# A change to a kernel

A Trainium2 kernel in raw Bass. Each change is traced through the code before it is run; then its result is given, and at the end why.

## The inputs

From the reference program:

~~~python
kernel_name = 'mk_gnn_resnorm_d2_gnn_r8_9a1a3d'
~~~

The reference program's inputs, by name, type and shape:

~~~text
x: float32 [3125, 1024]
src: int32 [50000]
dst: int32 [50000]
edge_weight: float32 [50000]
L0_gnn_W: float32 [1024, 1024]
L0_gnn_att_src: float32 [4, 256]
L0_gnn_att_dst: float32 [4, 256]
L0_gnn_bias: float32 [1024]
L1_gnn_W: float32 [1024, 1024]
L1_gnn_b: float32 [1024]
~~~

## The kernel

This version passes the check below. Parts that the changes do not touch are left out, as marked.

~~~python
from contextlib import ExitStack
import concourse.bass as bass
from concourse import mybir
P = 128
N = 3125
NT = -(-N // P)
NP = NT * P
D = 1024
KT = D // P
H = 4
C = D // H
E = 50000
EB = P
NB = -(-E // EB)
RING = 8
ITERS = -(-(NB + NT - 1) // RING)
VISITS = ITERS * RING
G = -(-VISITS // P)
VPAD = G * P
STEP = -(-VISITS // NT)
SPREAD = NT * STEP
AHEAD = 2
ROW1 = D + 4
NV = 10
BIG = float(2.0 ** 100)
SLOPE = 0.2
EPS = 1e-5
XP_BANKS = ((0, 1), (2, 3), (5, 6))
assert ITERS % 2 == 0 and SPREAD <= VPAD and VISITS + RING <= SPREAD and NT % 5 == 0
ALU = mybir.AluOpType
ACT = mybir.ActivationFunctionType
AX = mybir.AxisListType
F32 = mybir.dt.float32
BF16 = mybir.dt.bfloat16
I32 = mybir.dt.int32
class Tally:
    def __init__(self, sem):
        self.sem, self.n, self.off, self.start = sem, 0, 0, 0
    def inc(self, ins):
        ins.then_inc(self.sem, 1)
        self.n += 1
    def value(self):
        return self.off + self.n
    def enter(self, i, per):
        self.off, self.start, self.per = i * per, self.n, per
    def leave(self, count):
        assert self.n - self.start == self.per, (self.n - self.start, self.per)
        self.off, self.n = 0, self.start + count * self.per
class Tile:
    def __init__(self, turn, slot):
        self.turn, self.at = turn, turn * 2 + slot
    def __add__(self, n):
        return self.at + n
    def __sub__(self, n):
        return self.at - n
    def __mul__(self, n):
        return self.at * n
def gnn_kernel(nc, xT, x, src_blocks, dst_blocks, w_blocks, W0, att_src, att_dst, bias0, W1, bias1, out):
    ctx = ExitStack()
    with ctx:
        def sb(name, shape, dt=F32):
            return ctx.enter_context(nc.sbuf_tensor(name, shape, dt))
        def sem(name):
            return ctx.enter_context(nc.semaphore(name))
        xp_dram = nc.dram_tensor("xp_rows", [NP, D], F32, kind="Internal").ap()
        as_dram = nc.dram_tensor("source_scores", [NP, H], F32, kind="Internal").ap()
        rel_dram = nc.dram_tensor("relative_dst", [VPAD, EB], BF16, kind="Internal").ap()
        x1_dram = nc.dram_tensor("x1_rows", [NP, ROW1], F32, kind="Internal").ap()
        psum = ctx.enter_context(nc.psum_tensor("psum", [P, 8, 512], F32))
        bank = [psum[:, i, :] for i in range(8)]
        psum_flat = psum[:, :, :].rearrange("p b n -> p (b n)")
        def pair(b):
            return psum[:, 2 * b:2 * b + 2, :]
        sums = sb("sums", [P, NT * D])
        Wt = sb("Wt", [P, KT, D])
        rows = sb("rows", [P, RING * ROW1])
        vals = sb("vals", [P, SPREAD * NV])
        relT = sb("relT", [P, VPAD])
        srcT = sb("srcT", [P, VPAD], I32)
        hots = sb("hots", [P, 4, (1 + H) * P])
        iota_f = sb("iota_f", [P, EB])
        ident = sb("ident", [P, P])
        visit_no = sb("visit_no", [P, G])
        tab = sb("tab", [P, NT * 2 * H])
        nodesum = sb("nodesum", [P, NT * 3 * NV])
        tile_of = sb("tile_of", [1, VPAD], I32)
        fsrc = sb("fsrc", [P, NT])
        idx = sb("idx", [P, 2 * RING], I32)
        fdst = sb("fdst", [P, NT])
        zero1 = sb("zero1", [P, 1])
        valv = vals[:, :].rearrange("p (u k) -> p u k", k=NV)
        node_parts = nodesum[:, :].rearrange("p (j t k) -> p j t k", t=3, k=NV)
        nodev = node_parts[:, :, 0, :]
        tabv = tab[:, :].rearrange("p (j k) -> p j k", k=2 * H)
        def cut(tensor, at, n):
            return tensor[:, at:at + n]
        xT_flat = [cut(rows, b * D, D) for b in range(5)]
        xT_ring = [f.rearrange("p (k n) -> p k n", k=KT) for f in xT_flat]
        xp_stage = [cut(rows, (5 + b) * D, D) for b in range(2)]
        row_ring = [cut(rows, q * ROW1, ROW1) for q in range(RING)]
        x_in = [cut(rows, b * D, D) for b in range(2)]
        xp_in = [cut(rows, (2 + b) * D, D) for b in range(2)]
        mix = [cut(rows, (4 + b) * D, D) for b in range(2)]
        x1_out = [cut(rows, 6 * D + b * ROW1, ROW1) for b in range(2)]
        agg = [cut(rows, b * D, D) for b in range(2)]
        aggT = [cut(rows, (2 + b) * D, D).rearrange("p (k n) -> p k n", k=KT) for b in range(2)]
        x1_in = [cut(rows, (6 + b) * D, D) for b in range(2)]
        W_flat = Wt[:, :, :].rearrange("p k n -> p (k n)")
        parts_cols = SPREAD * 3 * NV // 2
        val_parts = W_flat[:, 0:parts_cols].bitcast(BF16)
        val_parts4 = val_parts.rearrange("p (u t k) -> p u t k", t=3, k=NV)
        bias_split = W_flat[0:1, 0:3 * D // 2].bitcast(BF16)
        bias_parts = W_flat[0:3, parts_cols:parts_cols + D // 2].bitcast(BF16)
        bias_row = W_flat[0:1, parts_cols + D // 2:parts_cols + D // 2 + D]
        left = W_flat[:, parts_cols + D // 2 + D:]
        val_rest = left[:, 0:RING * NV].rearrange("p (u k) -> p u k", k=NV)
        ones3 = left[0:3, RING * NV:RING * NV + P // 2].bitcast(BF16)
        hot_of = [hots[:, q, 0:P // 2].bitcast(BF16) for q in range(4)]
        hots_flat = hots[:, :, :].rearrange("p q c -> p (q c)")
        bias_at = hots_flat[:, 0:D]
        diag = [hots_flat[:, D + b * H * P:D + (b + 1) * H * P] for b in range(2)]
        spare = hots_flat[:, 2 * D:]
        r_self = spare[:, 0:NT * H]
# ... lines 124 to 130 left out
        def take(n):
            at = place[0]
            place[0] += n
            assert place[0] <= NT * D
            return cut(sums, at, n)
        def take3(a, b):
            return take(a * b).rearrange("p (a b) -> p a b", a=a)
        ad_flat = take(SPREAD * 2 * H)
        adT = ad_flat.rearrange("p (u k) -> p u k", k=2 * H)
        att = ad_flat[:, 0:2 * H * C].rearrange("p (h c) -> p h c", c=C)
        dump = ad_flat[:, 2 * H * C:2 * H * C + 4 * C]
        brk = take(2 * G * EB).rearrange("p (a g e) -> p a g e", a=2, g=G)
        lastT = take(VPAD)
        asT = take(2 * RING * H + VPAD * H)
        seg = take(2 * H * G * EB).rearrange("p (a h g e) -> p a h g e", a=2, h=H, g=G)
# ... lines 146 to 185 left out
        tabT = carry_flat[0:NT, 0:2 * H * P]
        chosen = rst_flat[0:NT, 0:VPAD]
        tile_row = rst_flat[0:1, VPAD:2 * VPAD]
        asT3 = asT.rearrange("p (u h) -> p u h", h=H)[:, 2 * RING:, :]
        seg_flat = seg.rearrange("p a h g e -> p (a h g e)")
        ends_i, ends_t, ends_f, endk = (seg_flat[:, n * 2 * NB:(n + 1) * 2 * NB] for n in range(4))
        ends_i, ends_t = ends_i.bitcast(I32), ends_t.bitcast(I32)
        span, ones_row = (seg_flat[:, n * NB:(n + 1) * NB] for n in (8, 9))
        ones_tiles = tip.rearrange("p a g h -> p (a g h)")[0:1, 0:NT]
# ... lines 195 to 204 left out
        def S(name):
            if name not in s:
                s[name] = sem(name)
            return s[name]
        for name in """vector_order vector_passed pool_order pool_passed consts ends_in W0_in att_in xT_in0 xT_in1 xT_in2 xT_in3 xT_in4
            xT_scored block_ends_ready block_ends_spread blocks_known blocks_in tiles_ready tiles_turned
            rel_clamped rel_stored rel_bc0 rel_bc1 rel_bc2 rel_bc3 rel_bc4 tile_row_ready tile_row_spread scores_turned chosen_ready visit_tab_done visit_tab_taken scratch_used score_rows_taken scores_in_columns scores_kept normal_ready sums_zero0 last_taken hotT_ready hotT_used
            spread_done spread_taken block_tips block_tips_turned tips_shifted tips_back wa_ready scores_out scores_stored
            edge_turned edge_taken src_index_ready xp_done xp_taken xp_copied xp_stored0 xp_stored1 W1_in
            index_copied scores_got0 scores_got1 source_scores_ready histo_ready histo_used histo_done histo_flags
            as_turned first_scan carry_turned carry_ready seeds_turned seg_ready seg_turned seg_taken exp_in exp_out
            weights_in0 sums_zero factors_in factors_out
            rows_in0 rows_in1 rows_in2 rows_in3 rows_in4 rows_in5 rows_in6 rows_in7
            rows_used0 rows_used1 hot_ready0 hot_ready1 scaled_v0 scaled_v1 scaled_a0 scaled_a1 sums_taken0 sums_taken1
            bias0_in bias1_in bias_cut bias_parts_in values_cut values_ready x_in0 x_in1 xp_in0 xp_in1 self_in self_out self_ready diag_ready mixed sums_mixed variance0 variance1
            deviation0 deviation1 x_free x1_ready x1_stored0 x1_stored1
            agg_ready agg_turned aggT_ready product_ready product_taken x1_free x1_in0 x1_in1 out_ready out_stored0 out_stored1
            dst_sq_in dst_sq_out sums_zero1""".split():
            S(name)
        v, a, pe, gp, sp = nc.vector, nc.scalar, nc.tensor, nc.gpsimd, nc.sync
        def by_tiles(eng, body):
            with eng.Fori(0, NT // 2) as i:
                body(Tile(i, 0), 0)
                body(Tile(i, 1), 1)
            body(NT - 1, 0)
        def turn_of(j, b):
            return (j - b) // 2 if isinstance(j, int) else j.turn
        def ahead(eng, body):
            with eng.Fori(0, (NT - 3) // 2) as i:
                body(Tile(i, 0), 0)
                body(Tile(i, 1), 1)
            body(NT - 3, 0)
        def by_visits(eng, body):
            with eng.Fori(0, ITERS) as i:
                for k in range(RING):
                    body(i, k)
        def by_steps(eng, body):
            with eng.Fori(0, NT // 5) as i:
                for b in range(5):
                    body(i, b)
        def load_xT(eng, slots):
            with eng.Fori(0, NT // 5) as i:
                for b in slots:
                    eng.wait_ge(s["xT_scored"], i * 5 + b + 1)
                    eng.dma_start(xT_flat[b], xT[bass.ds(i * (5 * P) + b * P, P), :]).then_inc(s[f"xT_in{b}"], 16)
        block = ctx.enter_context(nc.Block())
        @block.sync
        def _(eng):
            with nc.allow_non_contiguous_dma(reason="two words of each block"):
                eng.dma_start(ends_i[0:1, 0:NB], dst_blocks[0:NB, 0:1].rearrange("b e -> e b")).then_inc(s["ends_in"], 16)
                eng.dma_start(ends_i[0:1, NB:2 * NB],
                              dst_blocks[0:NB, EB - 1:EB].rearrange("b e -> e b")).then_inc(s["ends_in"], 16)
            eng.dma_start(Wt[:, :, :], W0.rearrange("(k p) n -> p k n", p=P)).then_inc(s["W0_in"], 16)
            eng.dma_start(att[:, 0:H, :], att_src.unsqueeze(0).broadcast_to([P, H, C])).then_inc(s["att_in"], 16)
            eng.dma_start(att[:, H:2 * H, :], att_dst.unsqueeze(0).broadcast_to([P, H, C])).then_inc(s["att_in"], 16)
            load_xT(eng, (0, 2, 4))
            eng.wait_ge(s["rel_clamped"], 1)
            eng.dma_start(rel_dram.rearrange("(g s) e -> s g e", g=G), rel_c).then_inc(s["rel_stored"], 16)
            eng.wait_ge(s["rel_stored"], 16)
            flat = rel_dram.rearrange("s e -> (s e)").unsqueeze(0)
            for b in range(5):
                eng.wait_ge(s["xT_scored"], NT + b + 1)
                eng.dma_start(xT_flat[b], xT[b * P:(b + 1) * P, :]).then_inc(s[f"xT_in{b}"], 16)
            def load_rel(i, b):
                eng.wait_ge(s["hotT_ready"], i * 5 + b + (2 if b == 0 else 1))
                eng.dma_start(rel_bc[b % 2], flat[:, bass.ds(i * (5 * STEP * P) + b * STEP * P, STEP * P)]
                              .broadcast_to([P, STEP * P])).then_inc(s[f"rel_bc{b}"], 16)
            with eng.Fori(0, NT // 5 - 1) as i:
                for b in range(5):
                    load_rel(i, b)
                    eng.wait_ge(s["xp_done"], i * 10 + 2 * b + 2)
                    eng.dma_start(xT_flat[b], xT[bass.ds(i * (5 * P) + (5 + b) * P, P), :]).then_inc(s[f"xT_in{b}"], 16)
            for b in range(5):
                load_rel(NT // 5 - 1, b)
            eng.wait_ge(s["xp_done"], 2 * NT)
            eng.dma_start(bias_row, bias0.unsqueeze(0)).then_inc(s["bias0_in"], 16)
            eng.wait_ge(s["bias_cut"], 1)
            for part in range(3):
                eng.dma_start(bias_parts[part:part + 1, :], bias_split[:, part * D:(part + 1) * D]) \
                    .then_inc(s["bias_parts_in"], 16)
            eng.wait_ge(s["rows_used0"], RING + VISITS)
            eng.wait_ge(s["hot_ready0"], VISITS + AHEAD)
            def load_xp(j, b):
                eng.wait_ge(s["mixed"], j + 1)
                eng.dma_start(xp_in[b], xp_dram[bass.ds(j * P, P), :]).then_inc(s[f"xp_in{b}"], 16)
            by_tiles(eng, load_xp)
            eng.wait_ge(s["mixed"], NT + 2)
            eng.wait_ge(s["values_cut"], ITERS + 1)
            eng.wait_ge(s["rows_used1"], 5 * RING)
            eng.dma_start(Wt[:, :, :], W1.rearrange("(k p) n -> p k n", p=P)).then_inc(s["W1_in"], 16)
            eng.wait_ge(s["rows_used1"], RING + VISITS)
            eng.wait_ge(s["hot_ready1"], VISITS + AHEAD)
            eng.dma_start(bias_at, bias1.unsqueeze(0).broadcast_to([P, D])).then_inc(s["bias1_in"], 16)
            def load_x1(j, b):
                eng.wait_ge(s["x1_free"], j + 1)
                eng.dma_start(x1_in[b], x1_dram[bass.ds(j * P, P), 0:D]).then_inc(s[f"x1_in{b}"], 16)
            by_tiles(eng, load_x1)
        @block.gpsimd
        def _(eng):
            order = Tally(s["pool_order"])
            def passed(sem, value):
                eng.wait_ge(sem, value)
                eng.sem_inc(s["pool_passed"], 1)
# ... lines 308 to 310 left out
            for g in range(G):
                off = bass.IndirectOffsetOnAxis(ap=block_i[:, g:g + 1], axis=0)
                for to, dram in ((dst_i, dst_blocks), (src_i, src_blocks), (w_f, w_blocks)):
                    gp.indirect_dma_start(to[:, g, :], None, dram, off).then_inc(s["blocks_in"], 16)
            eng.wait_ge(s["src_index_ready"], 1)
            eng.wait_ge(s["scores_stored"], 16)
            turns = ITERS // 2
            def gather_scores(half, i, first):
                if not first:
                    passed(s[f"scores_got{half}"], i * (16 * RING))
# ... lines 321 to 326 left out
                for q in range(RING):
                    at = half * RING + q
                    gp.indirect_dma_start(stage[half][:, q * H:(q + 1) * H], None, as_dram,
                                          bass.IndirectOffsetOnAxis(ap=idx[:, at:at + 1], axis=0)) \
                        .then_inc(s[f"scores_got{half}"], 16)
            gather_scores(0, 0, True)
            gather_scores(1, 0, True)
# ... lines 334 to 338 left out
            for half in range(2):
                eng.wait_ge(s[f"scores_got{half}"], 16 * RING * turns)
                at = turns * 2 * RING * H + half * RING * H
                gp.tensor_copy(asT[:, at:at + RING * H], stage[half]).then_inc(s["source_scores_ready"], 1)
            def cut_values(i):
                at = valv[:, bass.ds(i * RING, RING), :]
                parts = [val_parts4[:, bass.ds(i * RING, RING), t, :] for t in range(3)]
                for t in range(3):
                    order.inc(gp.tensor_copy(parts[t], at if t == 0 else val_rest))
                    passed(order.sem, order.value())
                    if t < 2:
                        order.inc(gp.tensor_tensor(val_rest, at if t == 0 else val_rest, parts[t], ALU.subtract))
                        passed(order.sem, order.value())
                eng.sem_inc(s["values_cut"], 1)
            def gather_rows(layer, table, width):
                def visits(i, k):
                    passed(s[f"rows_used{layer}"], i * RING + k + 2)
                    order.inc(gp.tensor_copy(idx[:, k:k + 2], srcT[:, bass.ds(i * RING + k, 2)]))
                    passed(order.sem, order.value())
                    for q in (k, k + 1):
                        gp.indirect_dma_start(row_ring[q][:, 0:width], None, table,
                                              bass.IndirectOffsetOnAxis(ap=idx[:, q:q + 1], axis=0)) \
                            .then_inc(s[f"rows_in{q}"], 16)
                def turn(i, cut_here):
                    for k in range(0, RING, 2):
                        visits(i, k)
                        if cut_here and k == 2:
                            cut_values(i + 1)
# ... lines 367 to 380 left out
            def store_x1(j, b):
                eng.wait_ge(s["x_free"], j + 3)
                gp.tensor_copy(sums[:, bass.ds(j * D, D)], zero1[:, :].broadcast_to([P, D])).then_inc(s["sums_zero1"], 1)
                eng.wait_ge(s["x1_ready"], j + 3)
                gp.dma_start(x1_dram[bass.ds(j * P, P), :], x1_out[b]).then_inc(s[f"x1_stored{b}"], 16)
# ... lines 386 to 389 left out
            def store_out(j, b):
                eng.wait_ge(s["out_ready"], j + 1)
                gp.dma_start(out[bass.ds(j * P, P), :], mix[b]).then_inc(s[f"out_stored{b}"], 16)
            with eng.Fori(0, NT // 2) as i:
                store_out(i * 2, 0)
                store_out(i * 2 + 1, 1)
            eng.wait_ge(s["out_ready"], NT)
            gp.dma_start(out[(NT - 1) * P:N, :], mix[0][0:N - (NT - 1) * P, :]).then_inc(s["out_stored0"], 16)
            eng.wait_ge(s["out_stored0"], 16 * (NT - NT // 2))
            eng.wait_ge(s["out_stored1"], 16 * (NT // 2))
        @block.tensor
        def _(eng):
# ... lines 402 to 421 left out
            for n, item in enumerate((src_f, rel_f, w_f, brk[:, 1])):
                for g in range(G):
                    ins = pe.transpose(bank[(0, 1, 3, 6)[n]][:, g * P:(g + 1) * P], item[:, g, :], ident[:, :])
                ins.then_inc(s["edge_taken"], 1)
            eng.wait_ge(s["wa_ready"], KT * 2 * H)
            eng.wait_ge(s["last_taken"], 1)
            with eng.Fori(0, NT // 5) as i:
# ... lines 429 to 474 left out
            pe.matmul(bank[4][:, 0:4 * NT], zeros, zeros[:, 0:4 * NT], start=False, stop=True,
                      skip_group_check=True).then_inc(s["histo_done"], 1)
            eng.wait_ge(s["xp_taken"], 4 + 2 * NT)
            for g in range(G):
# ... lines 479 to 502 left out
            def carry_rows(layer):
                def visit(i, k):
                    b = k % 2
                    eng.wait_ge(s[f"scaled_a{layer}"], i * RING + k + 1)
                    eng.wait_ge(s[f"sums_taken{layer}"], i * RING + k + 1)
                    eng.wait_ge(s[f"rows_in{k}"], i * 16 + 16 * ITERS * layer + 16)
                    if layer == 0:
                        for h in range(H):
                            pe.matmul(psum[:, 2 * b + h // 2, (h % 2) * C:(h % 2 + 1) * C],
                                      hots[:, k % 4, (1 + h) * P:(2 + h) * P], row_ring[k][:, h * C:(h + 1) * C],
                                      start=(h % 2 == 0), stop=True, skip_group_check=True)
                        if k == 0:
                            eng.wait_ge(s["values_cut"], i + 1)
                        ins = pe.matmul(bank[4 + b][:, 0:3 * NV], hot_of[k % 4],
                                        val_parts[:, bass.ds(i * (RING * 3 * NV) + k * 3 * NV, 3 * NV)], start=True,
                                        stop=True)
                    else:
                        for c in range(2):
                            ins = pe.matmul(psum[:, 2 * b + c, :], hots[:, k % 4, P:2 * P],
                                            row_ring[k][:, c * 512:(c + 1) * 512], start=True, stop=True)
                    ins.then_inc(s[f"rows_used{layer}"], 1)
                by_visits(eng, visit)
# ... lines 525 to 527 left out
            def self_loop(j, b):
                eng.wait_ge(s["diag_ready"], j + 1)
                eng.wait_ge(s[f"xp_in{b}"], turn_of(j, b) * 16 + 16)
                eng.wait_ge(s["sums_mixed"], j + 1)
                for c in range(2):
                    pe.matmul(psum[:, 2 * b + c, :], ones3, bias_parts[:, c * 512:(c + 1) * 512], start=True, stop=False,
                              skip_group_check=True)
                    for h in (2 * c, 2 * c + 1):
                        ins = pe.matmul(psum[:, 2 * b + c, (h % 2) * C:(h % 2 + 1) * C], diag[b][:, h * P:(h + 1) * P],
                                        xp_in[b][:, h * C:(h + 1) * C], start=False, stop=True, skip_group_check=True)
                ins.then_inc(s["mixed"], 1)
            by_tiles(eng, self_loop)
            carry_rows(1)
            eng.wait_ge(s["W1_in"], 16)
            eng.wait_ge(s["sums_taken1"], 2 + VISITS)
            def turn_sums(j, b):
                eng.wait_ge(s["agg_ready"], j + 1)
                if not (isinstance(j, int) and j == 0):
                    eng.wait_ge(s["aggT_ready"], j)
                for k in range(KT):
                    ins = pe.transpose(psum[:, 4 + k // 4, (k % 4) * P:(k % 4 + 1) * P], agg[b][:, k * P:(k + 1) * P],
                                       ident[:, :])
                ins.then_inc(s["agg_turned"], 1)
            def product(j, b):
                eng.wait_ge(s["aggT_ready"], j + 1)
                eng.wait_ge(s["product_taken"], j + 1)
                for c in range(2):
                    for k in range(KT):
                        ins = pe.matmul(psum[:, 2 * b + c, :], aggT[b][:, k, :], Wt[:, k, c * 512:(c + 1) * 512],
                                        start=(k == 0), stop=(k == KT - 1))
                ins.then_inc(s["product_ready"], 1)
            turn_sums(0, 0)
            turn_sums(1, 1)
            ahead(eng, lambda j, b: (product(j, b), turn_sums(j + 2, b)))
            product(NT - 2, 1)
            product(NT - 1, 0)
        @block.scalar
        def _(eng):
            load_xT(eng, (1, 3))
            eng.wait_ge(s["xT_scored"], 5 + NT)
            a.copy(score_rows[:, 3 * 512:], psum_flat[0:2 * H, 3 * 512:NP]).then_inc(s["score_rows_taken"], 1)
            eng.wait_ge(s["scores_out"], 1)
            with nc.allow_non_contiguous_dma(reason="four scores per node"):
                a.dma_start(as_dram.rearrange("(j p) h -> p j h", p=P), tabv[:, :, 0:H]).then_inc(s["scores_stored"], 16)
            eng.wait_ge(s["scores_turned"], 1)
            for c in range(2):
                ins = a.copy(tabT[:, c * 512:(c + 1) * 512], bank[c][0:NT, :])
            ins.then_inc(s["chosen_ready"], 1)
            for k in range(2 * H):
                eng.wait_ge(s["visit_tab_done"], k + 1)
                a.copy(visit_tab[:, :, k], bank[k][:, 0:SPREAD]).then_inc(s["visit_tab_taken"], 1)
            def take_xp(i, b, first):
                slot = b % 2
                if not (first and b < 2):
                    eng.wait_ge(s[f"xp_stored{slot}"], (i * 3 + b // 2) * 16 if slot == 0 else (i * 2 + b // 2) * 16)
                for c in range(2):
                    eng.wait_ge(s["xp_done"], i * 10 + b * 2 + c + 1)
                    a.copy(xp_stage[slot][:, c * 512:(c + 1) * 512], bank[XP_BANKS[b % 3][c]][:, :]).then_inc(s["xp_taken"], 1)
                eng.wait_ge(s["xp_taken"], 4 + i * 10 + b * 2 + 2)
                a.dma_start(xp_dram[bass.ds(i * (5 * P) + b * P, P), :], xp_stage[slot]).then_inc(s[f"xp_stored{slot}"], 16)
            for b in range(5):
                take_xp(0, b, True)
            with eng.Fori(0, NT // 5 - 1) as i:
                for b in range(5):
                    take_xp(i + 1, b, False)
            eng.wait_ge(s["spread_taken"], 1 + NT)
            eng.wait_ge(s["histo_done"], 1)
            a.copy(sums[:, late:], zero1[:, :].broadcast_to([P, NT * D - late]))
            eng.wait_ge(s["factors_in"], 1)
            a.activation(hist_f[:, 0:2 * NT], hist_f[:, 0:2 * NT], ACT.Sqrt).then_inc(s["factors_out"], 1)
# ... lines 598 to 600 left out
            eng.wait_ge(s["scratch_used"], 1)
            a.copy(sums[:, late // 2:late], zero1[:, :].broadcast_to([P, late - late // 2])).then_inc(s["sums_zero0"], 1)
            def scale0(i, k):
                eng.wait_ge(s["hot_ready0"], i * RING + k + 1)
                for h in range(H):
                    ins = a.activation(hots[:, k % 4, (1 + h) * P:(2 + h) * P], hot_of[k % 4], ACT.Copy,
                                       scale=vals[:, bass.ds(i * (RING * NV) + k * NV + h, 1)])
                ins.then_inc(s["scaled_a0"], 1)
# ... lines 609 to 617 left out
            def make_diag(j, b):
                eng.wait_ge(s["mixed"], j + 1)
                for h in range(H):
                    ins = a.activation(diag[b][:, h * P:(h + 1) * P], ident[:, :], ACT.Copy,
                                       scale=c_self[:, bass.ds(j * H + h, 1)])
                ins.then_inc(s["diag_ready"], 1)
            def deviate(layer):
                def one(j, b):
                    eng.wait_ge(s[f"variance{layer}"], j + 1)
                    a.activation(spread[b][:, 1:2], spread[b][:, 0:1], ACT.Sqrt).then_inc(s[f"deviation{layer}"], 1)
                return one
            def apply_norm(j, b):
                eng.wait_ge(s["normal_ready"], j + 1)
                a.activation(x1_out[b][:, 0:D], mix[b], ACT.Identity, bias=shifted[b], scale=spread[b][:, 0:1]) \
                    .then_inc(s["x1_ready"], 1)
            def load_x(j, b):
                eng.wait_ge(s["x_free"], j + 1)
                a.dma_start(x_in[b], x[bass.ds(j * P, P), :]).then_inc(s[f"x_in{b}"], 16)
            make_diag(0, 0)
            make_diag(1, 1)
            make_diag(2, 0)
            deviate(0)(0, 0)
            load_x(2, 0)
            with eng.Fori(0, NT // 2 - 1) as i:
                make_diag(i * 2 + 3, 1)
                deviate(0)(i * 2 + 1, 1)
                load_x(i * 2 + 3, 1)
                apply_norm(i * 2, 0)
                make_diag(i * 2 + 4, 0)
                deviate(0)(i * 2 + 2, 0)
                load_x(i * 2 + 4, 0)
                apply_norm(i * 2 + 1, 1)
            deviate(0)(NT - 2, 1)
            apply_norm(NT - 3, 0)
            deviate(0)(NT - 1, 0)
            apply_norm(NT - 2, 1)
            apply_norm(NT - 1, 0)
            def scale1(i, k):
                eng.wait_ge(s["hot_ready1"], i * RING + k + 1)
                eng.wait_ge(s[f"rows_in{k}"], i * 16 + 16 * ITERS + 16)
                ins = a.activation(hots[:, k % 4, P:2 * P], hots[:, k % 4, 0:P], ACT.Copy, scale=row_ring[k][:, D:D + 1])
                ins.then_inc(s["scaled_a1"], 1)
            by_visits(eng, scale1)
            def scale_sums(j, b):
                if not (isinstance(j, int) and j < 2):
                    eng.wait_ge(s["agg_turned"], j - 1)
                a.activation(agg[b], sums[:, bass.ds(j * D, D)], ACT.Copy, scale=fdst[:, bass.ds(j + 0, 1)]) \
                    .then_inc(s["agg_ready"], 1)
            def take_turned(j, b):
                eng.wait_ge(s["agg_turned"], j + 1)
                if not (isinstance(j, int) and j < 2):
                    eng.wait_ge(s["product_ready"], j - 1)
                a.copy(aggT[b].rearrange("p k n -> p (k n)"), psum[:, 4:6, :].rearrange("p c n -> p (c n)")) \
                    .then_inc(s["aggT_ready"], 1)
            eng.wait_ge(s["sums_taken1"], 2 + VISITS)
            for j in range(2):
                scale_sums(j, j)
                take_turned(j, j)
            ahead(eng, lambda j, b: (scale_sums(j + 2, b), take_turned(j + 2, b), deviate(1)(j, b)))
            deviate(1)(NT - 2, 1)
            deviate(1)(NT - 1, 0)
        @block.vector
        def _(eng):
            order = Tally(s["vector_order"])
            def then(ins):
                order.inc(ins)
                eng.wait_ge(order.sem, order.value())
            eng.sem_inc(s["xT_scored"], 5)
            eng.sem_inc(s["hotT_ready"], 2)
            eng.sem_inc(s["spread_taken"], 1)
            eng.sem_inc(s["xp_taken"], 4)
            eng.sem_inc(s["histo_used"], 2)
            for layer in range(2):
                eng.sem_inc(s[f"rows_used{layer}"], RING)
                eng.sem_inc(s[f"sums_taken{layer}"], 2)
            for name in ("x_free", "mixed", "sums_mixed", "product_taken", "x1_free", "x1_ready"):
                eng.sem_inc(s[name], 2)
            v.memset(zero1[:, :], 0.0)
# ... lines 696 to 699 left out
            v.memset(ones_row, 1.0)
            v.memset(vals[:, :], 0.0)
            v.memset(nodesum[:, :], 0.0)
            v.memset(asT, 0.0)
# ... lines 704 to 706 left out
            then(v.tensor_scalar(ident[:, :], iota_f[:, 0:P], visit_no[:, 0:1], None, ALU.is_equal))
            v.memset(valv[:, :, NV - 1], 1.0)
            eng.wait_ge(s["ends_in"], 32)
            then(v.tensor_single_scalar(ends_t[0:1, :], ends_i[0:1, :], 7, ALU.arith_shift_right))
# ... lines 711 to 730 left out
            v.tensor_copy(tile_row, bank[2][0:1, 0:VPAD])
            v.tensor_copy(tile_of[:, :], bank[2][0:1, 0:VPAD]).then_inc(s["tile_row_ready"], 1)
            eng.wait_ge(s["W0_in"], 16)
            eng.wait_ge(s["att_in"], 32)
# ... lines 735 to 750 left out
            eng.wait_ge(s["block_tips_turned"], 1)
            v.tensor_copy(shift[0:2, 1:VPAD + 1], bank[7][0:2, 0:VPAD]).then_inc(s["tips_shifted"], 1)
            eng.wait_ge(s["tips_back"], 1)
            then(v.tensor_copy(near, bank[4][:, 0:4 * G].rearrange("p (a g k) -> p a g k", a=2, g=G)))
# ... lines 755 to 795 left out
            def spread_step(i, b):
# ... lines 797 to 799 left out
                v.tensor_scalar(hotT[slot], rel_bc[slot], visit_no[:, 0:1], None, ALU.is_equal).then_inc(s["hotT_ready"], 1)
                eng.wait_ge(s["histo_used"], i * 5 + b + (2 if b == 0 else 1))
                for u in range(STEP):
                    v.tensor_scalar(lo_hot[slot][:, u * P:(u + 1) * P], iota_b, lo_f[:, bass.ds(u0 + u, 1)], None,
# ... lines 804 to 845 left out
            eng.sem_inc(s["bias_cut"], 1)
            def scan(side, h, g, first):
                o, p_, d_ = seg[:, side, h, g, :], pen[:, side, g, :], bank[g][:, h * EB:(h + 1) * EB]
                if side:
                    o, p_, d_ = o[:, ::-1], p_[:, ::-1], d_[:, ::-1]
                return v.tensor_tensor_scan(o, p_, d_, -BIG if first else seed[:, side, g, h:h + 1], ALU.add, ALU.max)
# ... lines 852 to 886 left out
            then(v.scalar_tensor_tensor(mm, mm, SLOPE, mm, ALU.mult, ALU.max))
            v.tensor_tensor(adT[:, :, 0:H], e, mm, ALU.subtract).then_inc(s["exp_in"], 1)
            for h in range(H):
                ins = v.tensor_tensor(valv[:, :, H + h], mm[:, :, h], last[:, 0:SPREAD], ALU.mult)
# ... lines 891 to 896 left out
            def build(layer, i, k):
                eng.wait_ge(s[f"rows_used{layer}"], i * RING + k + RING - 3)
                u = i * RING + k
                if layer == 0:
                    ins = v.tensor_scalar(hot_of[k % 4], iota_f[:, :], relT[:, bass.ds(u, 1)], None, ALU.is_equal)
                else:
                    ins = v.tensor_scalar(hots[:, k % 4, 0:P], iota_f[:, :], relT[:, bass.ds(u, 1)],
                                          vals[:, bass.ds(u * NV + 2 * H, 1)], ALU.is_equal, ALU.mult)
                ins.then_inc(s[f"hot_ready{layer}"], 1)
            def take_sums(layer, i, k):
                n = i * RING + k
                j = eng.value_load(tile_of[0:1, bass.ds(n, 1)], min_val=0, max_val=NT - 1)
                eng.wait_ge(s[f"rows_used{layer}"], n + RING + 1)
                eng.wait_ge(s[f"sums_taken{layer}"], n + 2)
                to = sums[:, bass.ds(j * D, D)]
                ins = v.tensor_tensor(to, to, pair(k % 2).rearrange("p c n -> p (c n)"), ALU.add)
                if layer == 0:
                    to = nodesum[:, bass.ds(j * (3 * NV), 3 * NV)]
                    ins = v.tensor_tensor(to, to, bank[4 + k % 2][:, 0:3 * NV], ALU.add)
                ins.then_inc(s[f"sums_taken{layer}"], 1)
            def edge_loop(layer):
                for k in range(AHEAD):
                    build(layer, 0, k)
                with eng.Fori(0, ITERS) as i:
                    for k in range(RING):
                        build(layer, i, k + AHEAD)
                        take_sums(layer, i, k)
                eng.wait_ge(s[f"sums_taken{layer}"], 2 + VISITS)
# ... lines 925 to 949 left out
            eng.sem_inc(s["self_ready"], 1)
            def normalize(j, b, to):
                for c in range(2):
                    ins = v.bn_stats(stats[b][:, c * 6:(c + 1) * 6], mix[b][:, c * 512:(c + 1) * 512])
                then(ins)
                eng.sem_inc(s["vector_passed"], 1)
                then(v.bn_aggr(moments[b], stats[b]))
                v.tensor_scalar(spread[b][:, 0:1], moments[b][:, 1:2], EPS, None, ALU.add).then_inc(s["variance1"], 1)
                eng.wait_ge(s["deviation1"], j + 1)
                then(v.reciprocal(spread[b][:, 0:1], spread[b][:, 1:2]))
                return v.tensor_scalar(to, mix[b], moments[b][:, 0:1], spread[b][:, 0:1], ALU.subtract, ALU.mult)
            def mix0(j, b):
                eng.wait_ge(s["mixed"], j + 3)
                for h in range(H):
                    part = sums[:, bass.ds(j * D + h * C, C)]
                    ins = v.scalar_tensor_tensor(part, part, r_self[:, bass.ds(j * H + h, 1)],
                                                 psum[:, 2 * b + h // 2, (h % 2) * C:(h % 2 + 1) * C], ALU.mult, ALU.add)
                ins.then_inc(s["sums_mixed"], 1)
                eng.wait_ge(s["sums_mixed"], j + 3)
                eng.wait_ge(s[f"x_in{b}"], turn_of(j, b) * 16 + 16)
                eng.wait_ge(s["x1_ready"], j + 1)
                v.scalar_tensor_tensor(mix[b], sums[:, bass.ds(j * D, D)], 0.0, x_in[b], ALU.max, ALU.add).then_inc(s["x_free"], 1)
                eng.wait_ge(s["x_free"], j + 3)
                for c in range(2):
# ... lines 974 to 977 left out
                v.tensor_scalar(spread[b][:, 0:1], moments[b][:, 1:2], EPS, None, ALU.add).then_inc(s["variance0"], 1)
            def norm0(j, b, first=False):
                if not first:
                    eng.wait_ge(s[f"x1_stored{b}"], turn_of(j, b) * 16)
                v.tensor_copy(x1_out[b][:, D:D + 1], fsrc[:, bass.ds(j + 0, 1)])
                eng.wait_ge(s["deviation0"], j + 1)
                then(v.reciprocal(spread[b][:, 0:1], spread[b][:, 1:2]))
                v.scalar_tensor_tensor(shifted[b], moments[b][:, 0:1], -1.0, spread[b][:, 0:1], ALU.mult, ALU.mult) \
                    .then_inc(s["normal_ready"], 1)
            def tiles0():
                mix0(0, 0)
                mix0(1, 1)
                norm0(0, 0, True)
                mix0(2, 0)
                norm0(1, 1, True)
                with eng.Fori(1, NT // 2) as i:
                    order.enter(i - 1, 6)
                    mix0(Tile(i, 1), 1)
                    norm0(Tile(i, 0), 0)
                    mix0(Tile(i + 1, 0), 0)
                    norm0(Tile(i, 1), 1)
                    order.leave(NT // 2 - 1)
                norm0(NT - 1, 0)
            def tiles_with_first(finish, per):
                finish(0, 0, True)
                finish(1, 1, True)
                with eng.Fori(1, NT // 2) as i:
                    order.enter(i - 1, 2 * per)
                    finish(Tile(i, 0), 0)
                    finish(Tile(i, 1), 1)
                    order.leave(NT // 2 - 1)
                finish(NT - 1, 0)
            for b in range(2):
                v.memset(x1_out[b][:, D:], 0.0)
            tiles0()
            edge_loop(1)
            def finish1(j, b, first=False):
                eng.wait_ge(s["product_ready"], j + 1)
                if not first:
                    eng.wait_ge(s[f"out_stored{b}"], turn_of(j, b) * 16)
                v.tensor_tensor(mix[b], pair(b).rearrange("p c n -> p (c n)"), bias_at, ALU.add) \
                    .then_inc(s["product_taken"], 1)
                eng.wait_ge(s["product_taken"], j + 3)
                eng.wait_ge(s[f"x1_in{b}"], turn_of(j, b) * 16 + 16)
                then(v.scalar_tensor_tensor(mix[b], mix[b], 0.0, x1_in[b], ALU.max, ALU.add))
                eng.sem_inc(s["x1_free"], 1)
                normalize(j, b, mix[b]).then_inc(s["out_ready"], 1)
            eng.wait_ge(s["bias1_in"], 16)
            tiles_with_first(finish1, 4)
def kernel(x, src, dst, edge_weight, L0_gnn_W, L0_gnn_att_src, L0_gnn_att_dst, L0_gnn_bias, L1_gnn_W, L1_gnn_b):
    import numpy as np
    import concourse.bacc as bacc
    from concourse.bass_utils import run_bass_kernel_spmd
    x = np.asarray(x)
    xpad = np.zeros((NP, D), x.dtype)
    xpad[:N] = x
    def blocks(v, fill):
        v = np.asarray(v)
        b = np.full(((NB + 1) * EB,), fill, v.dtype)
        b[:E] = v
        return b.reshape(NB + 1, EB)
    arrays = {
        "xT": np.ascontiguousarray(xpad.reshape(NT, P, KT, P).transpose(0, 3, 2, 1)).reshape(NT * P, D), "x": xpad,
        "src_blocks": blocks(src, NP - 1), "dst_blocks": blocks(dst, NP - 1), "w_blocks": blocks(edge_weight, 1),
        "W0": np.asarray(L0_gnn_W), "att_src": np.asarray(L0_gnn_att_src), "att_dst": np.asarray(L0_gnn_att_dst),
        "bias0": np.asarray(L0_gnn_bias), "W1": np.asarray(L1_gnn_W), "bias1": np.asarray(L1_gnn_b),
    }
    nc = bacc.Bacc("TRN2", target_bir_lowering=False, num_devices=1)
    args = {n: nc.dram_tensor(n, v.shape, mybir.dt.from_np(v.dtype), kind="ExternalInput").ap() for n, v in arrays.items()}
    out = nc.dram_tensor("out", (N, D), F32, kind="ExternalOutput").ap()
    gnn_kernel(nc, **args, out=out)
    r = run_bass_kernel_spmd(nc, [arrays], core_ids=[0])
    return r.results[0]["out"]
~~~

## The check

Each version is built for the chip and then run in the instruction-level simulator with its race detector on. The run must end, and the outputs must be finite and agree with the reference within bounds. A version can fail by a data race, a semaphore race, a deadlock, NaN or inf, wrong values, a read of memory that it has not written, or a refusal by the build. The simulator fills memory that was never written with NaN and refuses most reads of bytes that still belong to an earlier tile.

## Change 1, to the kernel above

~~~diff
--- before.py
+++ after.py
@@ -25,12 +25,14 @@
 BIG = float(2.0 ** 100)
 SLOPE = 0.2
 EPS = 1e-5
+WHOLE = KT
 XP_BANKS = ((0, 1), (2, 3), (5, 6))
 assert ITERS % 2 == 0 and SPREAD <= VPAD and VISITS + RING <= SPREAD and NT % 5 == 0
 ALU = mybir.AluOpType
 ACT = mybir.ActivationFunctionType
 AX = mybir.AxisListType
 F32 = mybir.dt.float32
+F32R = mybir.dt.float32r
 BF16 = mybir.dt.bfloat16
 I32 = mybir.dt.int32
 class Tally:
@@ -71,13 +73,16 @@
         psum_flat = psum[:, :, :].rearrange("p b n -> p (b n)")
         def pair(b):
             return psum[:, 2 * b:2 * b + 2, :]
-        sums = sb("sums", [P, NT * D])
-        Wt = sb("Wt", [P, KT, D])
-        rows = sb("rows", [P, RING * ROW1])
-        vals = sb("vals", [P, SPREAD * NV])
-        relT = sb("relT", [P, VPAD])
-        srcT = sb("srcT", [P, VPAD], I32)
-        hots = sb("hots", [P, 4, (1 + H) * P])
+        shapes = (("sums", [P, NT * D]), ("Wt", [P, KT * D]), ("rows", [P, RING * ROW1]), ("vals", [P, SPREAD * NV]),
+                  ("relT", [P, VPAD]), ("srcT", [P, VPAD]), ("hots", [P, 4 * (1 + H) * P]))
+        with ExitStack() as first_names:
+            sums, Wt, rows, vals, relT, srcT, hots = (first_names.enter_context(nc.sbuf_tensor(n, shape, F32))
+                                                      for n, shape in shapes)
+        sums_r, Wt_r, rows_r, vals_r, relT_r, srcT_r, hots_r = (sb(n + "_parts", shape, F32R) for n, shape in shapes)
+        Wt = Wt[:, :].rearrange("p (k n) -> p k n", k=KT)
+        Wt_r = Wt_r[:, :].rearrange("p (k n) -> p k n", k=KT)
+        srcT = srcT[:, :].bitcast(I32)
+        hots = hots[:, :].rearrange("p (q n) -> p q n", q=4)
         iota_f = sb("iota_f", [P, EB])
         ident = sb("ident", [P, P])
         visit_no = sb("visit_no", [P, G])
@@ -105,6 +110,8 @@
         agg = [cut(rows, b * D, D) for b in range(2)]
         aggT = [cut(rows, (2 + b) * D, D).rearrange("p (k n) -> p k n", k=KT) for b in range(2)]
         x1_in = [cut(rows, (6 + b) * D, D) for b in range(2)]
+        aggT_high = [rows_r[:, (2 + b) * D:(3 + b) * D].rearrange("p (k n) -> p k n", k=KT) for b in range(2)]
+        W_high = [cut(sums_r, k * D, D) for k in range(KT)]
         W_flat = Wt[:, :, :].rearrange("p k n -> p (k n)")
         parts_cols = SPREAD * 3 * NV // 2
         val_parts = W_flat[:, 0:parts_cols].bitcast(BF16)
@@ -218,10 +225,15 @@
             rows_used0 rows_used1 hot_ready0 hot_ready1 scaled_v0 scaled_v1 scaled_a0 scaled_a1 sums_taken0 sums_taken1
             bias0_in bias1_in bias_cut bias_parts_in values_cut values_ready x_in0 x_in1 xp_in0 xp_in1 self_in self_out self_ready diag_ready mixed sums_mixed variance0 variance1
             deviation0 deviation1 x_free x1_ready x1_stored0 x1_stored1
-            agg_ready agg_turned aggT_ready product_ready product_taken x1_free x1_in0 x1_in1 out_ready out_stored0 out_stored1
+            W_high_ready W_low_ready aggT_low_ready agg_ready agg_turned aggT_ready product_ready product_taken x1_free x1_in0 x1_in1 out_ready out_stored0 out_stored1
             dst_sq_in dst_sq_out sums_zero1""".split():
             S(name)
         v, a, pe, gp, sp = nc.vector, nc.scalar, nc.tensor, nc.gpsimd, nc.sync
+        def low_of_W(k):
+            return vals_r[:, k * D:(k + 1) * D] if k < KT // 2 else Wt_r[:, k, :]
+        def low_of_sums(b, half):
+            to = hots_r[:, D + half * 512:D + (half + 1) * 512] if b == 0 else (relT_r, srcT_r)[half][:, :]
+            return to.rearrange("p (k n) -> p k n", n=P)
         def by_tiles(eng, body):
             with eng.Fori(0, NT // 2) as i:
                 body(Tile(i, 0), 0)
@@ -229,11 +241,6 @@
             body(NT - 1, 0)
         def turn_of(j, b):
             return (j - b) // 2 if isinstance(j, int) else j.turn
-        def ahead(eng, body):
-            with eng.Fori(0, (NT - 3) // 2) as i:
-                body(Tile(i, 0), 0)
-                body(Tile(i, 1), 1)
-            body(NT - 3, 0)
         def by_visits(eng, body):
             with eng.Fori(0, ITERS) as i:
                 for k in range(RING):
@@ -540,10 +547,12 @@
             carry_rows(1)
             eng.wait_ge(s["W1_in"], 16)
             eng.wait_ge(s["sums_taken1"], 2 + VISITS)
-            def turn_sums(j, b):
+            def turn_sums(j, b, low=True):
                 eng.wait_ge(s["agg_ready"], j + 1)
                 if not (isinstance(j, int) and j == 0):
-                    eng.wait_ge(s["aggT_ready"], j)
+                    eng.wait_ge(s["aggT_ready"], j + 0)
+                if low:
+                    eng.wait_ge(s["aggT_low_ready"], j - WHOLE)
                 for k in range(KT):
                     ins = pe.transpose(psum[:, 4 + k // 4, (k % 4) * P:(k % 4 + 1) * P], agg[b][:, k * P:(k + 1) * P],
                                        ident[:, :])
@@ -556,11 +565,47 @@
                         ins = pe.matmul(psum[:, 2 * b + c, :], aggT[b][:, k, :], Wt[:, k, c * 512:(c + 1) * 512],
                                         start=(k == 0), stop=(k == KT - 1))
                 ins.then_inc(s["product_ready"], 1)
-            turn_sums(0, 0)
-            turn_sums(1, 1)
-            ahead(eng, lambda j, b: (product(j, b), turn_sums(j + 2, b)))
-            product(NT - 2, 1)
-            product(NT - 1, 0)
+            def product_in_parts(j, b, first=False):
+                eng.wait_ge(s["aggT_ready"], j + 1)
+                eng.wait_ge(s["aggT_low_ready"], j - (WHOLE - 1))
+                eng.wait_ge(s["product_taken"], j + 1)
+                for k in range(KT):
+                    for c in range(2):
+                        pe.matmul(psum[:, 2 * b + c, :], aggT_high[b][:, k, :], W_high[k][:, c * 512:(c + 1) * 512],
+                                  start=(k == 0), stop=False, skip_group_check=True)
+                for k in range(KT):
+                    for c in range(2):
+                        pe.matmul(psum[:, 2 * b + c, :], low_of_sums(b, k // 4)[:, k % 4, :],
+                                  W_high[k][:, c * 512:(c + 1) * 512], start=False, stop=False, skip_group_check=True)
+                for k in range(KT):
+                    if first:
+                        eng.wait_ge(s["W_low_ready"], k + 1)
+                    for c in range(2):
+                        ins = pe.matmul(psum[:, 2 * b + c, :], aggT_high[b][:, k, :],
+                                        low_of_W(k)[:, c * 512:(c + 1) * 512], start=False, stop=(k == KT - 1),
+                                        skip_group_check=True)
+                ins.then_inc(s["product_ready"], 1)
+            turn_sums(0, 0, low=False)
+            turn_sums(1, 1, low=False)
+            with eng.Fori(0, WHOLE // 2 - 1) as i:
+                product(Tile(i, 0), 0)
+                turn_sums(Tile(i + 1, 0), 0, low=False)
+                product(Tile(i, 1), 1)
+                turn_sums(Tile(i + 1, 1), 1, low=False)
+            product(WHOLE - 2, 0)
+            turn_sums(WHOLE, 0, low=False)
+            product(WHOLE - 1, 1)
+            turn_sums(WHOLE + 1, 1)
+            eng.wait_ge(s["W_high_ready"], KT)
+            product_in_parts(WHOLE, 0, first=True)
+            turn_sums(WHOLE + 2, 0)
+            with eng.Fori(WHOLE // 2, NT // 2 - 1) as i:
+                product_in_parts(Tile(i, 1), 1)
+                turn_sums(Tile(i + 1, 1), 1)
+                product_in_parts(Tile(i + 1, 0), 0)
+                turn_sums(Tile(i + 2, 0), 0)
+            product_in_parts(NT - 2, 1)
+            product_in_parts(NT - 1, 0)
         @block.scalar
         def _(eng):
             load_xT(eng, (1, 3))
@@ -663,17 +708,42 @@
                     eng.wait_ge(s["agg_turned"], j - 1)
                 a.activation(agg[b], sums[:, bass.ds(j * D, D)], ACT.Copy, scale=fdst[:, bass.ds(j + 0, 1)]) \
                     .then_inc(s["agg_ready"], 1)
-            def take_turned(j, b):
+            def take_turned(j, b, part=True):
                 eng.wait_ge(s["agg_turned"], j + 1)
                 if not (isinstance(j, int) and j < 2):
                     eng.wait_ge(s["product_ready"], j - 1)
-                a.copy(aggT[b].rearrange("p k n -> p (k n)"), psum[:, 4:6, :].rearrange("p c n -> p (c n)")) \
+                to = aggT_high[b] if part else aggT[b]
+                a.copy(to.rearrange("p k n -> p (k n)"), psum[:, 4:6, :].rearrange("p c n -> p (c n)")) \
                     .then_inc(s["aggT_ready"], 1)
+            def high_of_W(k):
+                eng.wait_ge(s["agg_ready"], k + 1)
+                a.copy(sums_r[:, bass.ds(k * D, D)], W_flat[:, bass.ds(k * D, D)]).then_inc(s["W_high_ready"], 1)
             eng.wait_ge(s["sums_taken1"], 2 + VISITS)
+            eng.wait_ge(s["W1_in"], 16)
             for j in range(2):
                 scale_sums(j, j)
-                take_turned(j, j)
-            ahead(eng, lambda j, b: (scale_sums(j + 2, b), take_turned(j + 2, b), deviate(1)(j, b)))
+                take_turned(j, j, part=False)
+            def whole(j, b):
+                scale_sums(j + 2, b)
+                take_turned(j + 2, b, part=False)
+                high_of_W(j + 0)
+                deviate(1)(j + 0, b)
+            with eng.Fori(0, WHOLE // 2 - 1) as i:
+                whole(Tile(i, 0), 0)
+                whole(Tile(i, 1), 1)
+            for j in (WHOLE - 2, WHOLE - 1):
+                high_of_W(j)
+                scale_sums(j + 2, j % 2)
+                take_turned(j + 2, j % 2)
+                deviate(1)(j, j % 2)
+            def in_parts(j, b):
+                scale_sums(j + 2, b)
+                take_turned(j + 2, b)
+                deviate(1)(j + 0, b)
+            in_parts(WHOLE, 0)
+            with eng.Fori(WHOLE // 2, NT // 2 - 1) as i:
+                in_parts(Tile(i, 1), 1)
+                in_parts(Tile(i + 1, 0), 0)
             deviate(1)(NT - 2, 1)
             deviate(1)(NT - 1, 0)
         @block.vector
@@ -998,15 +1068,6 @@
                     norm0(Tile(i, 1), 1)
                     order.leave(NT // 2 - 1)
                 norm0(NT - 1, 0)
-            def tiles_with_first(finish, per):
-                finish(0, 0, True)
-                finish(1, 1, True)
-                with eng.Fori(1, NT // 2) as i:
-                    order.enter(i - 1, 2 * per)
-                    finish(Tile(i, 0), 0)
-                    finish(Tile(i, 1), 1)
-                    order.leave(NT // 2 - 1)
-                finish(NT - 1, 0)
             for b in range(2):
                 v.memset(x1_out[b][:, D:], 0.0)
             tiles0()
@@ -1023,7 +1084,47 @@
                 eng.sem_inc(s["x1_free"], 1)
                 normalize(j, b, mix[b]).then_inc(s["out_ready"], 1)
             eng.wait_ge(s["bias1_in"], 16)
-            tiles_with_first(finish1, 4)
+            def cut_W(k):
+                eng.wait_ge(s["W_high_ready"], k + 1)
+                if isinstance(k, int):
+                    to, whole, high = low_of_W(k), Wt[:, k, :], sums[:, k * D:(k + 1) * D]
+                else:
+                    at = bass.ds(k * D, D)
+                    to, whole, high = vals_r[:, at], W_flat[:, at], sums[:, at]
+                v.tensor_tensor(to, whole, high, ALU.subtract).then_inc(s["W_low_ready"], 1)
+            def cut_sums(j, b):
+                eng.wait_ge(s["aggT_ready"], j + 1)
+                eng.wait_ge(s["product_ready"], j - 1)
+                for half in range(2):
+                    ins = v.tensor_tensor(low_of_sums(b, half), bank[4 + half].rearrange("p (k n) -> p k n", n=P),
+                                          aggT[b][:, half * 4:half * 4 + 4, :], ALU.subtract)
+                ins.then_inc(s["aggT_low_ready"], 1)
+            finish1(0, 0, True)
+            finish1(1, 1, True)
+            with eng.Fori(1, 1 + KT // 4) as i:
+                order.enter(i - 1, 8)
+                for b in range(2):
+                    finish1(Tile(i, b), b)
+                    cut_W((i - 1) * 2 + b)
+                order.leave(KT // 4)
+            cut_sums(WHOLE, 0)
+            finish1(WHOLE - 2, 0)
+            eng.wait_ge(s["product_ready"], WHOLE)
+            for k in range(KT // 2, KT):
+                cut_W(k)
+            cut_sums(WHOLE + 1, 1)
+            finish1(WHOLE - 1, 1)
+            cut_sums(WHOLE + 2, 0)
+            finish1(WHOLE, 0)
+            with eng.Fori(WHOLE // 2, NT // 2 - 1) as i:
+                order.enter(i - WHOLE // 2, 8)
+                cut_sums(Tile(i + 1, 1), 1)
+                finish1(Tile(i, 1), 1)
+                cut_sums(Tile(i + 2, 0), 0)
+                finish1(Tile(i + 1, 0), 0)
+                order.leave(NT // 2 - 1 - WHOLE // 2)
+            finish1(NT - 2, 1)
+            finish1(NT - 1, 0)
 def kernel(x, src, dst, edge_weight, L0_gnn_W, L0_gnn_att_src, L0_gnn_att_dst, L0_gnn_bias, L1_gnn_W, L1_gnn_b):
     import numpy as np
     import concourse.bacc as bacc
~~~

### Trace

1. The diff, in order:
   - Adds WHOLE = KT = 8 and F32R.
   - Allocates seven tensors (sums, Wt, rows, vals, relT, srcT, hots) in a short-lived stack, then allocates seven F32R tensors of the same shapes.
   - Adds `aggT_high` (rows columns 2D to 4D) and `W_high` (sums columns 0 to 8D).
   - Adds semaphores W_high_ready, W_low_ready and aggT_low_ready.
   - Adds `low_of_W` (vals, then Wt) and `low_of_sums` (hots, or relT and srcT); removes `ahead`.
   - PE: low waits in `turn_sums`, `product_in_parts` and a new schedule.
   - ACT: `high_of_W` and a new schedule.
   - DVE: `cut_W`, `cut_sums`, a new schedule; `tiles_with_first` removed.

2. Constants. NB = 391, ITERS = 52, VISITS = 416, G = 4, VPAD = 512, STEP = 17, SPREAD = 425, NT = 25. vals has 4250 columns and four W parts need 4096. hots has 2560 and the highest use of it by the low parts is D + 1024 = 2048. relT and srcT have 512 each, exactly one half. All indices fit.

3. Do the F32R tensors cover the same bytes? The generator is unpacked inside the `with`, so all seven are allocated, then released, then seven of identical sizes are requested in the same order before anything else. Equal order and sizes give equal addresses, so no space is added. Allocator internals are not printed. The old handles remain usable as addresses; `Wt`, `srcT` and `hots` become APs, and their later uses are all slices, rearranges or bitcasts.

4. Who writes each F32R operand under that name? aggT_high: `a.copy(to...)` with `part=True`. W_high: `a.copy(sums_r[...])`. low_of_W: the `cut_W` subtract into vals_r or Wt_r. low_of_sums: `cut_sums` into hots_r, relT_r and srcT_r. Every matmul in `product_in_parts` has both operands F32R, a 512-column output and one bank. `cut_sums` takes one PSUM input and one SBUF input, which the Trainium skill's PSUM page permits.

5. Are old contents dead? vals and relT are last read by `build(1)` on DVE, ahead of the last `take_sums(1)`; DVE overwrites them only after its own wait for sums_taken1 = 2 + VISITS. srcT feeds the gpsimd index copies, which precede the gathers, hence rows_in, rows_used1 and sums_taken1 = 2 + VISITS, awaited by DVE (gather_rows is partly left out). hots D to 2D is diag and ring space, finished with the carry; bias_at is 0 to D and spare starts at 2D, so neither is touched. sums columns k are overwritten after `agg_ready >= k + 1`, when `scale_sums(k)` has read them.

6. Does the in-place W cut destroy W too early? For k = 4 to 7 the destination is Wt itself. DVE waits `product_ready >= 8`, so products 0 to 7, the only ones using whole W, are done; `W_high_ready >= k + 1` covers the ACT read. For k < 4 the destination is vals, so the cuts during loop i = 1, 2 leave Wt intact. ACT now waits W1_in before reading Wt, and DVE inherits that through W_high_ready.

7. PSUM banks 4 and 5. `cut_sums(8)` reads them after aggT_ready 9, so ACT has finished its copy. `turn_sums(9)` would overwrite them, but waits `aggT_low_ready >= 1`, set by that cut. `turn_sums(8)` has low=False, and tile 7 has no cut. For tile 24 the wait is 16, met by the cut of tile 23. No PE write or ACT read meets the DVE read.

8. Low buffer reuse. `cut_sums(10)` writes hots after product_ready 9, so product 8 is complete. aggT_high for tile 10 is rewritten after product_ready 9, and product 8 had waited aggT_low_ready 1, so the DVE read of the earlier contents is past too. For tile 24 both waits are 23, meaning product 22 is done.

9. Whole-phase progress. PE runs product 0, turn 2, up to product 5, turn 7, then product 6, turn 8, product 7, turn 9. ACT `whole(3)` does high_of_W(3) before deviate(3), so the W_high_ready wait of cut_W(3), which DVE reaches after finish1(5), is met by then. finish1(5) needs deviation 6, from `whole(5)`, which needs turn 7 and product 5; product 5 needs product_taken 6, i.e. finish1(3). Open.

10. Could the crossover deadlock?
    - ACT take_turned(8) needs agg_turned 9 and product_ready 7; product 6 needs product_taken 7 = 2 + finish1(0..4). Met.
    - DVE cut_sums(8), then finish1(6), giving variance 7, answered by deviate(6).
    - ACT high_of_W(7) follows. DVE waits product_ready 8; product 7 needs product_taken 8, from finish1(5). Then cut_W(4..7) needs W_high_ready 8, just provided.
    - PE turn 9 needs agg_ready 10 and low 1; ACT take_turned(9) follows; DVE cut_sums(9) takes aggT_ready 10.
    - PE product 8 needs product_taken 9 (finish1(6)), low 1, W_high 8 and W_low 8. Turn 10 needs low 2, from cut_sums(9).
    - cut_sums(10) needs aggT_ready 11 and product_ready 9, both reachable without finish1(8).

    No cycle appears.

11. Steady loop, i = 4 to 10. PE: product 9, turn 11, product 10, turn 12; the last trip is product 21, turn 23, product 22, turn 24, then products 23 and 24. ACT: in_parts 9 and 10, up to 21 and 22, then deviate 23 and 24. DVE: cuts 11 and 12, finishes 9 and 10; last trip cuts 23 and 24, finishes 21 and 22, then 23 and 24. In the first trip cut 11 needs turn 11 after product 9, which needs product_taken 10, i.e. finish1(7), already issued. Every tile is covered once.

12. Tally. finish1 adds one `then` plus three in `normalize`: 4 each, 8 per trip; the cuts add none. `leave(2)` matches Fori(1, 3), and `leave(7)` matches Fori(4, 11). Values continue correctly. The three new semaphores each have one producer engine and only grow, so no wait can be met by a different increment.

13. Arithmetic. High·high, low·high and high·low accumulate in one bank, `start` only at the first k per bank. Only the low·low product is dropped; W_high and low parts index the same k. The two banks keep separate groups, as the PSUM page's has_written rule requires.

14. Forecast. No fault was found. The riskiest new access is the in-place cut of Wt, closed by `eng.wait_ge(s["product_ready"], WHOLE)`; next is the PSUM read in `cut_sums`, closed by the `aggT_low_ready` wait in `turn_sums`. The remaining doubt is the builder's handling of the two-name allocation and F32R. A pass is expected.

Verdict before the run: it passes the check (chance of passing: 83 in 100).

### Result

The version read memory that it had not written, or went out of bounds.

~~~text
RuntimeError: Attempt to read data for sbuf tensor sums (id: 6) accessed memory that's potentially conflicting with
  - sums_parts (line 64, 
~~~

## Trying a fix

The message, cut after `line 64,`, refuses a read through `sums` (id: 6) of bytes held as `sums_parts`; line 64 belongs to the latter name. The change gives each space two names. `high_of_W` writes W's high part with `a.copy(sums_r[:, bass.ds(k * D, D)], ...)`. `cut_W` waits `W_high_ready >= k + 1`, then reads those bytes as `sums[:, at]`, or `sums[:, k * D:(k + 1) * D]` later. The order is right, the name is not; this read likely raised the message. `cut_sums` has the same slip: `take_turned` writes `aggT_high[b]` in `rows_r`, and the subtract reads `aggT[b]` in `rows`. A repair must read each value under its writer's name, as plain F32. The writers must stay F32R for the matmuls, so the three reads change.

~~~diff
--- before.py
+++ after.py
@@ -113,4 +113,7 @@
         aggT_high = [rows_r[:, (2 + b) * D:(3 + b) * D].rearrange("p (k n) -> p k n", k=KT) for b in range(2)]
         W_high = [cut(sums_r, k * D, D) for k in range(KT)]
+        sums_high = sums_r[:, :].bitcast(F32)
+        rows_high = rows_r[:, :].bitcast(F32)
+        aggT_cut = [cut(rows_high, (2 + b) * D, D).rearrange("p (k n) -> p k n", k=KT) for b in range(2)]
         W_flat = Wt[:, :, :].rearrange("p k n -> p (k n)")
         parts_cols = SPREAD * 3 * NV // 2
@@ -1088,8 +1091,8 @@
                 eng.wait_ge(s["W_high_ready"], k + 1)
                 if isinstance(k, int):
-                    to, whole, high = low_of_W(k), Wt[:, k, :], sums[:, k * D:(k + 1) * D]
+                    to, whole, high = low_of_W(k), Wt[:, k, :], sums_high[:, k * D:(k + 1) * D]
                 else:
                     at = bass.ds(k * D, D)
-                    to, whole, high = vals_r[:, at], W_flat[:, at], sums[:, at]
+                    to, whole, high = vals_r[:, at], W_flat[:, at], sums_high[:, at]
                 v.tensor_tensor(to, whole, high, ALU.subtract).then_inc(s["W_low_ready"], 1)
             def cut_sums(j, b):
@@ -1098,5 +1101,5 @@
                 for half in range(2):
                     ins = v.tensor_tensor(low_of_sums(b, half), bank[4 + half].rearrange("p (k n) -> p k n", n=P),
-                                          aggT[b][:, half * 4:half * 4 + 4, :], ALU.subtract)
+                                          aggT_cut[b][:, half * 4:half * 4 + 4, :], ALU.subtract)
                 ins.then_inc(s["aggT_low_ready"], 1)
             finish1(0, 0, True)
~~~

Every high part is now written and read under `sums_parts` or `rows_parts`, and the F32 view changes no byte, address, semaphore or count. Whole W stays under `Wt`, whole turned sums under `rows`, and the low parts are already read under their writers' names. The risks are that the simulator assigns bytes at allocation, so that even earlier reads of `sums` fail, that an F32 view of an F32R tensor is refused, or a hidden later fault. A pass is likelier than not. Chance of passing: 77 in 100.

The patched version passed the check.

The pass confirms that reading the high parts under their writers' names removes the refusal, and that no later fault stops the check. The three hunks ran together, so the run proves none alone. The patch only quiets the check: bytes, waits and arithmetic are as before, and the patched version was not run on a chip. It gives up nothing of the change and adds no order.

## Why change 1 failed

The rule that fits the message and the pass is that, in most reads, bytes last written under one tensor name may not be read under another. It is drawn from the runs; the stated check does not spell it out in those words. Before the change each space had a single name, so no read could break it. `scale_sums` still reads `sums`, but each of its first eight reads precedes the `high_of_W` of those columns. `W_high_ready` and `aggT_ready` already order the mended reads. By the code, only the checker objects.

The trace in hindsight. Step 3 went wrong: "The old handles remain usable as addresses". Equal placement was taken to make either name valid for any read, without checking which name last wrote the bytes.

Step 4 then asked "Who writes each F32R operand under that name?" only for the matmul operands, which do match. It named `cut_W` and `cut_sums` as writers and left their inputs unchecked by name. Steps 6 and 7 checked the time order of those reads, and that part holds.

The check's stated refusal of reads by which tile the bytes belong to was a reason to pair each elementwise input with its writer, although here the conflicting name is the one allocated later.

Step 14 left a doubt about the two-name allocation with the builder, although the simulator's read check was the place to test it. The counts in steps 7, 8, 10 and 12 recount correctly.

To carry over. When a change allocates a second tensor over the bytes of a released one, match every read, including the inputs of elementwise instructions, to the name that last wrote those bytes. Correct semaphore order and equal addresses do not satisfy this checker.
